# A change to a kernel

A Trainium2 kernel in raw Bass. Each change is traced through the code before it is run; then its result is given, and at the end why.

## The inputs

From the reference program:

~~~python
kernel_name = 'mk_flamingo_gated_d1_seqx_r4_573a83'
~~~

The reference program's inputs, by name, type and shape:

~~~text
x: float32 [16, 128, 256]
ctx_1024: float32 [16, 128, 256]
g_xattn: float32 [1]
g_ffn: float32 [1]
L0_xattn_Wq: float32 [256, 256]
L0_xattn_bq: float32 [256]
L0_xattn_Wk: float32 [256, 256]
L0_xattn_bk: float32 [256]
L0_xattn_Wv: float32 [256, 256]
L0_xattn_bv: float32 [256]
L0_xattn_Wo: float32 [256, 256]
L0_xattn_bo: float32 [256]
L0_ffn_Wg: float32 [256, 16]
L0_ffn_W1: float32 [16, 256, 512]
L0_ffn_b1: float32 [16, 512]
L0_ffn_W11: float32 [16, 256, 512]
L0_ffn_b11: float32 [16, 512]
L0_ffn_W2: float32 [16, 512, 256]
L0_ffn_b2: float32 [16, 256]
L0_ffn_Ws1: float32 [256, 1024]
L0_ffn_bs1: float32 [1024]
L0_ffn_Ws11: float32 [256, 1024]
L0_ffn_bs11: float32 [1024]
L0_ffn_Ws2: float32 [1024, 256]
L0_ffn_bs2: float32 [256]
~~~

## The kernel

This version passes the check below. Parts that the changes do not touch are left out, as marked.

~~~python
from contextlib import ExitStack
import concourse.bass as bass
from concourse import mybir
P = 128
F32 = mybir.dt.float32
F32R = mybir.dt.float32r
I32 = mybir.dt.int32
U32 = mybir.dt.uint32
ALU = mybir.AluOpType
ACT = mybir.ActivationFunctionType
AX = mybir.AxisListType
TILES = 16
D = 256
DC = D // P
CTX = 128
NH = 16
DH = D // NH
HG = P // DH
RT = 2
RH = HG // RT
CW = 2 * DH
E = 16
HID = 512
HC = HID // P
SHID = 1024
SC = SHID // P
HALVES = SHID // HID
EPS = 1e-5
SCALE = DH ** -0.5
PAIRS = TILES // 2
UNITS = 4
TOKENS = TILES * P
TOPK = 2
BLOCKS = (TOPK * TOKENS + E * (P - 1)) // P
ROWS = BLOCKS * P
XBUFS = 4
AHEAD = 6
LOOPED = (BLOCKS - 1 - AHEAD) // 4 * 4
ITEMS = E + 2
USLOTS = 2
WSLOTS = 3
UCOLS = 2 * DC * HID
DCOLS = HC * D
BCOLS = 2 * HID + D
ZROWS = WSLOTS * DCOLS // D
ZDMAS = -(-BLOCKS // ZROWS)
GROUP = 4
PIECES = UNITS * (PAIRS - 4)
GATHERS = 8
NEXT_PIECES = 4
PAD = TILES // 2
EARLY = 2 * (PAIRS - 2)
C_ID, C_TRI, C_ONE, C_HM = 0, P, 2 * P, 3 * P
C_IE = C_HM + HG
C_IB = C_IE + E
C_IT = C_IB + BLOCKS
CONSTS = C_IT + TILES
B_Q, B_K, B_V, B_S1, B_S11 = 0, DC, 2 * DC, 3 * DC, 3 * DC + SC
BIASES = 3 * DC + 2 * SC
def flamingo_layer(nc, x, ctx_t, attn_w, col_bias, bo, g_xattn, g_ffn, w_gate, up_w, down_w, expert_bias,
                   bs2, consts, out):
    es = ExitStack()
    with es:
        def sb(name, shape, dt=F32):
            return es.enter_context(nc.sbuf_tensor(name, shape, dt))
        def sem(name):
            return es.enter_context(nc.semaphore(name))
        sorted_x = nc.dram_tensor("sorted_x", (ROWS, D), F32, kind="Internal").ap()
        sorted_y = nc.dram_tensor("sorted_y", (ROWS, D), F32, kind="Internal").ap()
        big = es.enter_context(nc.psum_tensor("big", [P, 2, 2, 512], F32))
        mid = es.enter_context(nc.psum_tensor("mid", [P, 2, 512], F32))
        work = es.enter_context(nc.psum_tensor("work", [P, 512], F32))
        last = es.enter_context(nc.psum_tensor("last", [P, 512], F32))
# ... lines 74 to 107 left out
        ARENA = 16128
        arena = sb("arena", [P, ARENA])
        taken = [0]
        def part(cols):
            taken[0] += cols
            assert taken[0] <= ARENA, taken[0]
            return arena[:, taken[0] - cols:taken[0]]
# ... lines 115 to 249 left out
        xs_ps = sem("xs_ps")
# ... lines 251 to 263 left out
        z_ps = sem("z_ps")
        z_taken = sem("z_taken")
        bs2_added = sem("bs2_added")
        bs2_ready = sem("bs2_ready")
# ... lines 268 to 275 left out
        def chunk_used(engine, n):
            h, c = divmod(n, HC)
            if c == HC - 1:
                engine.wait_ge(z_ps, TILES + GROUP * (h + 1))
            else:
                engine.wait_ge(gs_used, (HC - 1) * h + c + 1)
        block = es.enter_context(nc.Block())
        LAST = PAIRS - 1
# ... lines 284 to 298 left out
            def load_raw(i):
                sp.dma_start(raw[:, i % 2, :], up_w[i]).then_inc(raw_odd if i % 2 else raw_even, 16)
            def load_down(i):
                done = w_odd if i % 2 else w_even
                sp.dma_start(dring[:, i % WSLOTS, :], down_w[i]).then_inc(done, 16)
                if 0 < i <= E:
                    sp.dma_start(bring[:, i % WSLOTS, :], expert_bias[i - 1].partition_broadcast(P)).then_inc(done, 16)
# ... lines 306 to 316 left out
            def keep_xf(j):
                for b in range(2):
                    sp.wait_ge(xf_ready, 2 * j + b + 1)
                    sp.dma_start(xf_all[:, 2 * j + b, :], xfs[:, b, :]).then_inc(xf_kept, 16)
# ... lines 321 to 347 left out
        def _(pe):
            mm, tr = nc.tensor.matmul, nc.tensor.transpose
            def project_xnT(j, bank=work):
                pe.wait_ge(xn_ready, 2 * j + 2)
                for b in range(2):
                    for c in range(DC):
                        i = tr(bank[:, (2 * c + b) * P:(2 * c + b + 1) * P], xn[:, b, c * P:(c + 1) * P], ident)
                i.then_inc(xnT_ps, 1)
            def project(w, src, done, bank):
                for m in range(DC):
                    for c in range(DC):
                        i = mm(bank[:, m * 2 * P:(m + 1) * 2 * P], wqkvo[:, w, c, m * P:(m + 1) * P], src[:, c, :],
                               start=(c == 0), stop=(c == DC - 1))
                i.then_inc(done, 1)
            def project_k(j):
                pe.wait_ge(ctx_loaded, 16 * j + 16)
                project(1, ctxT, k_ps, work)
            def project_q(j, bank=work):
                pe.wait_ge(xnT_ready, j + 1)
                project(0, xnT, q_ps, bank)
            def project_v(j, bank=work):
                for b in range(2):
                    for c in range(DC):
                        i = mm(bank[:, b * D:(b + 1) * D], ctxT[:, c, b * CTX:(b + 1) * CTX], wqkvo[:, 2, c, :],
                               start=(c == 0), stop=(c == DC - 1))
                i.then_inc(v_ps, 1)
# ... lines 374 to 386 left out
            def transpose_probs(j, u):
                n = 4 * j + u
                pe.wait_ge(probs_ready, n + 1)
                for g in range(2):
                    if not (isinstance(n, int) and n < 1):
                        pe.wait_ge(pt_copied, 2 * n - 1 + g)
                    for h in range(4):
                        i = tr(mid[:, g, h * P:(h + 1) * P], probs[:, u % 2, 4 * g + h, :], ident)
                    i.then_inc(pt_ready, 1)
            def weigh_values(j, u, slot):
                n = 4 * j + u
                pe.wait_ge(v_copied, j + 1)
                if not (isinstance(n, int) and n < 1):
                    pe.wait_ge(heads_copied, n)
                pe.wait_ge(pt_copied, 2 * n + 2)
                for half in range(2):
                    for s in range(P // CW):
                        h = 2 * s + half
                        i = mm(last[s * CW:(s + 1) * CW, 0:P], vpad[:, slot, u, h, :], pT[:, h // 4, h % 4, :],
                               start=(half == 0), stop=(half == 1))
                i.then_inc(av_ready, 1)
            def project_out(j, b, bank=work):
                pe.wait_ge(heads_copied, 4 * j + 2 * b + 2)
                for m in range(DC):
                    i = mm(bank[:, 0:D], outT[:, 2 * b + m, :], wqkvo[:, 3, m, :], start=(m == 0), stop=(m == DC - 1))
                i.then_inc(o_ps, 1)
            def transpose_xf(j):
                pe.wait_ge(xf_ready, 2 * j + 2)
                for b in range(2):
                    for c in range(DC):
                        i = tr(work[:, (2 * c + b) * P:(2 * c + b + 1) * P], xfs[:, b, c * P:(c + 1) * P], ident)
                i.then_inc(xfT_ps, 1)
            def router(j):
                pe.wait_ge(xfT_ready, j + 1)
                for b in range(2):
                    for c in range(DC):
                        i = mm(work[:, b * P:(b + 1) * P], xfT[:, c, b * P:(b + 1) * P], wg_pad[:, c, :],
                               start=(c == 0), stop=(c == DC - 1))
                i.then_inc(lg_ps, 1)
# ... lines 426 to 432 left out
                    elif ahead:
                        scores(j + 1, u - 2)
                    if behind and u == 1:
                        pe.wait_ge(kT_ready, DC * j + 2 * DC) if ahead else pe.wait_ge(o_taken, 2 * j - 1)
                        project_out(j - 1, 1)
                    if ahead and u == 2:
                        pe.wait_ge(qT_ready, DC * j + 2 * DC)
                        project_v(j + 1)
                    if ahead2 and u == 3:
                        pe.wait_ge(xfT_ready, j) if behind else pe.wait_ge(v_copied, j + 2)
                        project_xnT(j + 2)
                    transpose_probs(j, u)
                    if ahead and u == 0:
                        pe.wait_ge(o_taken, 2 * j - 1) if behind else pe.wait_ge(xnT_ready, j + 2)
                        project_k(j + 1)
                    if ahead and u == 1:
                        pe.wait_ge(o_taken, 2 * j) if behind else pe.wait_ge(kT_ready, DC * j + 2 * DC)
                        project_q(j + 1)
                    if behind and u == 2:
                        pe.wait_ge(v_copied, j + 2) if ahead else pe.wait_ge(o_taken, 2 * j)
                        transpose_xf(j - 1)
                    if behind and u == 3:
                        if ahead2:
                            pe.wait_ge(xnT_ready, j + 3)
                        router(j - 1)
                    weigh_values(j, u, slot)
            pe.wait_ge(const_loaded, 16)
            project_xnT(0, mid[:, 0, :])
            pe.wait_ge(qk_w_loaded, 16)
            project_k(0)
            project_q(0, last)
            pe.wait_ge(vo_w_loaded, 16)
            project_v(0, mid[:, 1, :])
            scores(0, 0)
            scores(0, 1)
            pe.wait_ge(kT_ready, DC)
            project_xnT(1)
            pe.wait_ge(v_copied, 1)
            pe.wait_ge(wg_loaded, 16)
            pair(0, 0, True, True, False)
            pair(1, 1, True, True, True)
            with pe.Fori(1, LAST // 2) as i:
                for q in range(2):
                    pair(2 * i + q, q, True, True, True)
            pair(LAST - 1, 0, True, False, True)
            pair(LAST, 1, False, False, True)
            def shared_up(s, c, halves=range(2)):
                h, g = divmod(s, TILES // GROUP)
                n = HC * s + c
                if n >= 2 and 0 in halves:
                    pe.wait_ge(gsh_ready, n - 1)
                slot = (ITEMS - 1) % USLOTS if h else 0
                x_hi = [xfT_hi[:, k, GROUP * P * g:GROUP * P * (g + 1)] for k in range(DC)]
                x_lo = [xfT_lo[:, k, GROUP * P * g:GROUP * P * (g + 1)] for k in range(DC)]
                for w in halves:
                    for k in range(DC):
                        o = (w * DC + k) * HID + c * P
                        w_hi, w_lo = u_hi[:, slot, o:o + P], u_lo[:, slot, o:o + P]
                        mm(big[:, c % 2, w, :], w_hi, x_hi[k], start=(k == 0), stop=False)
                        mm(big[:, c % 2, w, :], w_hi, x_lo[k], start=False, stop=False)
                        i = mm(big[:, c % 2, w, :], w_lo, x_hi[k], start=False, stop=(k == DC - 1))
                if 1 in halves:
                    i.then_inc(sh_ps, 1)
            def shared_ups(s):
                for c in range(HC):
                    shared_up(s, c)
            def shared_down(s, tiles=range(GROUP)):
                slot = (ITEMS - 1) % WSLOTS if s >= TILES // GROUP else 0
                for t in tiles:
                    n = GROUP * s + t
                    if n >= 2:
                        pe.wait_ge(z_taken, n - 1)
                    for c in range(HC):
                        if t == 0:
                            pe.wait_ge(gsh_ready, HC * s + c + 1)
                        i = mm(zbank[t % 2][:, 0:D], gshT[:, s % 2, c, t * P:(t + 1) * P], dring[:, slot, c * D:(c + 1) * D],
                               start=(c == 0), stop=(c == HC - 1))
                    i.then_inc(z_ps, 1)
            pe.wait_ge(lg_taken, LAST)
            project_out(LAST, 0)
            project_out(LAST, 1, last)
            pe.wait_ge(split_done, 1)
            pe.wait_ge(xfT_kept, 2)
            shared_up(0, 0)
            shared_up(0, 1, [0])
            pe.wait_ge(o_taken, 2 * LAST + 2)
            transpose_xf(LAST)
            shared_up(0, 1, [1])
            router(LAST)
            shared_up(0, 2)
            pe.wait_ge(onehots_ready, 1)
            mm(mid[:, 1, 0:E], const[:, C_ONE:C_ONE + P], run[:, 0, PAD + TILES - 1, :], start=True, stop=True).then_inc(totals_ps, 1)
            mm(mid[:, 0, 0:TILES * E], const[:, C_TRI:C_TRI + P], oh[:, PAD:, :].rearrange("p t e -> p (t e)"), start=True, stop=False)
            mm(mid[:, 0, 0:TILES * E], const[:, C_ONE:C_ONE + P], run[:, 0, PAD - 1:PAD + TILES - 1, :].rearrange("p t e -> p (t e)"),
               start=False, stop=True).then_inc(rank_ps, 1)
            shared_up(0, 3)
            pe.wait_ge(xfT_kept, 4)
            shared_up(1, 0)
            shared_up(1, 1)
            shared_up(1, 2)
            shared_up(1, 3)
            pe.wait_ge(w_even, 32)
            shared_down(0)
            pe.wait_ge(xfT_kept, PAIRS)
            shared_ups(2)
            shared_down(1)
            shared_ups(3)
            shared_down(2)
            def item_of(b):
                return pe.value_load(blk_item[0:1, bass.ds(b, 1)], min_val=1, max_val=E)
            def transpose_rows(b, q):
                pe.wait_ge(xs_loaded[q], 4 * (b - q) + 16)
                if not (isinstance(b, int) and b < 1):
                    pe.wait_ge(xsT_ready, b)
                for c in range(DC):
                    i = tr(work[:, c * P:(c + 1) * P], xs[:, q, c * P:(c + 1) * P], ident)
                i.then_inc(xs_ps, 1)
            def up(b, p):
                item = item_of(b)
                slot = pe.snap(item % USLOTS)
                pe.wait_ge(split_done, pe.snap(item + 1))
                pe.wait_ge(w_even, pe.snap(32 * (item // 2) + 32))
                pe.wait_ge(w_odd, pe.snap(32 * ((item + 1) // 2)))
                pe.wait_ge(xsT_ready, b + 1)
                if not (isinstance(b, int) and b < 2):
                    pe.wait_ge(h_taken, b - 1)
                for w in range(2):
                    for k in range(DC):
                        o = (w * DC + k) * HID
                        x_hi, x_lo = xsT_hi[:, p, k * P:(k + 1) * P], xsT_lo[:, p, k * P:(k + 1) * P]
                        mm(big[:, p, w, :], x_hi, u_hi[:, slot, o:o + HID], start=(k == 0), stop=False)
                        mm(big[:, p, w, :], x_hi, u_lo[:, slot, o:o + HID], start=False, stop=False)
                        i = mm(big[:, p, w, :], x_lo, u_hi[:, slot, o:o + HID], start=False, stop=(k == DC - 1))
                i.then_inc(up_ps, 1)
            def transpose_hidden(b, p):
                pe.wait_ge(g_ready, b + 1)
                if not (isinstance(b, int) and b < 1):
                    pe.wait_ge(gT_ready, b)
                for c in range(HC):
                    i = tr(mid[:, 0, c * P:(c + 1) * P], gg[:, p, c * P:(c + 1) * P], ident)
                i.then_inc(gt_ps, 1)
            def down(b, p):
                slot = pe.snap(item_of(b) % WSLOTS)
                pe.wait_ge(gT_ready, b + 1)
                if not (isinstance(b, int) and b < 1):
                    pe.wait_ge(y_ready, b)
                for c in range(HC):
                    i = mm(mid[:, 1, 0:D], gT[:, p, c, :], dring[:, slot, c * D:(c + 1) * D], start=(c == 0), stop=(c == HC - 1))
                i.then_inc(down_ps, 1)
            pe.wait_ge(table_ready, 1)
            pe.wait_ge(rank_taken, 1)
            pe.wait_ge(z_taken, 3 * GROUP)
            def slot(n, q, rows, ahead):
                p = q % 2
                if ahead:
                    up(n + 1, 1 - p)
                if rows:
                    transpose_rows(n + 3, (q + 3) % XBUFS)
                transpose_hidden(n, p)
                down(n - 1, 1 - p)
            transpose_rows(0, 0)
            shared_down(3, range(1))
            transpose_rows(1, 1)
            up(0, 0)
            pe.wait_ge(xsT_ready, 2)
            shared_down(3, range(1, GROUP))
            pe.wait_ge(z_taken, 4 * GROUP)
            transpose_rows(2, 2)
            up(1, 1)
            transpose_rows(3, 3)
            transpose_hidden(0, 0)
            for n in range(1, 5):
                slot(n, n % XBUFS, True, True)
            with pe.Fori(1, LOOPED // 4) as i:
                for q in range(1, 5):
                    slot(4 * i + q, q % XBUFS, True, True)
            for n in range(LOOPED + 1, BLOCKS - 1):
                slot(n, n % XBUFS, n + 3 < BLOCKS, True)
            pe.wait_ge(h_taken, BLOCKS)
            pe.wait_ge(split_done, ITEMS)
            shared_up(4, 0)
            transpose_hidden(BLOCKS - 1, (BLOCKS - 1) % 2)
            down(BLOCKS - 2, BLOCKS % 2)
            shared_up(4, 1)
            down(BLOCKS - 1, (BLOCKS - 1) % 2)
            def last_down(n):
                h, c = divmod(n, HC)
                pe.wait_ge(gs_lo_ready, n + 1)
                if n == 0:
                    pe.wait_ge(d_split, 1)
                    pe.wait_ge(g_ready, BLOCKS)
                    pe.wait_ge(xsT_ready, BLOCKS)
                    pe.wait_ge(gT_ready, BLOCKS)
                    pe.wait_ge(y_ready, BLOCKS)
                for t in range(GROUP):
                    if c == 0 and h > 0:
                        pe.wait_ge(z_taken, TILES + GROUP * (h - 1) + t + 1)
                    g_hi, g_lo = gs_hi[:, n % 2, t * P:(t + 1) * P], gs_lo[:, n % 2, t * P:(t + 1) * P]
                    w_hi, w_lo = d_hi[:, c * D:(c + 1) * D], d_lo[:, c * D:(c + 1) * D]
                    mm(last_bank[t][:, 0:D], g_hi, w_hi, start=(c == 0), stop=False)
                    mm(last_bank[t][:, 0:D], g_hi, w_lo, start=False, stop=False)
                    i = mm(last_bank[t][:, 0:D], g_lo, w_hi, start=False, stop=(c == HC - 1))
                    if c == HC - 1:
                        i.then_inc(z_ps, 1)
                    elif t == GROUP - 1:
                        i.then_inc(gs_used, 1)
            for n in range(2, 4 * HC):
                shared_up(4 + n // HC, n % HC)
                last_down(n - 2)
            last_down(4 * HC - 2)
            last_down(4 * HC - 1)
        @block.scalar
        def _(act):
            act.wait_ge(gate_in_loaded, 32)
            nc.scalar.activation(tanh_g[:, :], gates_in[:, :], ACT.Tanh).then_inc(tanh_ready, 1)
            def exps(j, u):
                n = 4 * j + u
                act.wait_ge(negmax_ready, n + 1)
                if not (isinstance(n, int) and n < 2):
                    act.wait_ge(pt_ready, 2 * n - 2)
                for h in range(HG):
                    i = nc.scalar.activation(probs[:, u % 2, h, :], big[:, u % 2, h // 4, (h % 4) * CTX:(h % 4 + 1) * CTX],
                                             ACT.Exp, bias=nmax[:, u % 2, h:h + 1], accum_out=rsum[:, u % 2, h:h + 1])
                i.then_inc(exps_done, 1)
            def copy_probs(j, u):
                n = 4 * j + u
                if not (isinstance(n, int) and n < 1):
                    act.wait_ge(av_ready, n)
                for g in range(2):
                    act.wait_ge(pt_ready, 2 * n + g + 1)
                    nc.scalar.activation(pT[:, g, :, :].rearrange("p h q -> p (h q)"), mid[:, g, :], ACT.Copy) \
                        .then_inc(pt_copied, 1)
            def copy_heads(j, u):
                n = 4 * j + u
                act.wait_ge(av_ready, n + 1)
                nc.scalar.activation(outT[:, u, :], last[:, 0:P], ACT.Identity, bias=bias[:, B_V + u % 2:B_V + u % 2 + 1]) \
                    .then_inc(heads_copied, 1)
            def load_context(j):
                act.wait_ge(v_ps, j)
                act.dma_start(ctxT, ctx_t[j]).then_inc(ctx_loaded, 16)
            def pair(j, ahead, ahead2):
                for u in range(UNITS):
                    copy_probs(j, u)
                    if u < 2:
                        exps(j, u + 2)
                    elif ahead:
                        exps(j + 1, u - 2)
                    copy_heads(j, u)
                    if u == 2 and ahead2:
                        load_context(j + 2)
            act.wait_ge(bias_loaded, 16)
            load_context(1)
            exps(0, 0)
            exps(0, 1)
            pair(0, True, True)
            with act.Fori(1, LAST - 1) as j:
                pair(j, True, True)
            pair(LAST - 1, True, False)
            pair(LAST, False, False)
            act.wait_ge(raw_odd, 16)
            for n in range(NEXT_PIECES):
                part = slice(n * UCOLS // NEXT_PIECES, (n + 1) * UCOLS // NEXT_PIECES)
                nc.scalar.activation(u_hi[:, 1, part], raw_first[:, part], ACT.Copy).then_inc(next_hi, 1)
            def shared_silu(s, c):
                n = HC * s + c
                o = B_S1 + HC * (s // (TILES // GROUP)) + c
                act.wait_ge(sh_ps, n + 1)
                if n >= 2:
                    act.wait_ge(gsh_ready, n - 1)
                nc.scalar.activation(sil[:, c % 2, :], big[:, c % 2, 0, :], ACT.Silu, bias=bias[:, o:o + 1]) \
                    .then_inc(silu_ready, 1)
            for s in range(4):
                for c in range(HC):
                    shared_silu(s, c)
            act.wait_ge(gate_exp_in, 1)
            nc.scalar.activation(gtmp[:, 1, :], gtmp[:, 0, :], ACT.Exp).then_inc(gate_exp, 1)
            def silu(b, p):
                act.wait_ge(h1_ready, b + 1)
                if isinstance(b, int) and b < 1:
                    act.wait_ge(z_taken, 4 * GROUP - 1)
                else:
                    act.wait_ge(g_ready, b)
                nc.scalar.activation(last[:, :], hb1[:, p, :], ACT.Silu).then_inc(s_ready, 1)
            def copy_hidden(b, p):
                act.wait_ge(gt_ps, b + 1)
                if not (isinstance(b, int) and b < 2):
                    act.wait_ge(down_ps, b - 1)
                nc.scalar.activation(gT[:, p, :, :].rearrange("p c n -> p (c n)"), mid[:, 0, :], ACT.Copy).then_inc(gT_ready, 1)
            def load_rows(b, q):
                act.wait_ge(xs_ps, b - XBUFS + 1)
                act.dma_start(xs[:, q, :], sorted_x[bass.ds(b * P, P), :]).then_inc(xs_loaded[q], 16)
            def store_rows(b, p):
                act.wait_ge(y_ready, b + 1)
                act.dma_start(sorted_y[bass.ds(b * P, P), :], ysb[:, p, :]).then_inc(y_st_odd if p else y_st_even, 16)
            def slot(n, q, rows, store, ahead):
                if rows:
                    load_rows(n + AHEAD, (q + AHEAD) % XBUFS)
                if ahead:
                    silu(n + 1, 1 - q % 2)
                copy_hidden(n, q % 2)
                if store:
                    store_rows(n - 2, q % 2)
            act.wait_ge(scattered, 16 * TILES * TOPK)
            load_rows(4, 0)
            load_rows(5, 1)
            silu(0, 0)
            load_rows(6, 2)
            silu(1, 1)
            copy_hidden(0, 0)
            for n in range(1, 5):
                slot(n, n % XBUFS, True, n > 1, True)
            with act.Fori(1, LOOPED // 4) as i:
                for q in range(1, 5):
                    slot(4 * i + q, q % XBUFS, True, True, True)
            for n in range(LOOPED + 1, BLOCKS):
                slot(n, n % XBUFS, n + AHEAD < BLOCKS, True, n + 1 < BLOCKS)
            def round_hidden(n):
                h, c = divmod(n, HC)
                act.wait_ge(gsh_ready, TILES + n + 1)
                if n >= 2:
                    chunk_used(act, n - 2)
                nc.scalar.activation(gs_hi[:, n % 2, :], gshT[:, h % 2, c, :], ACT.Copy).then_inc(gs_hi_ready, 1)
            for n in range(4 * HC):
                shared_silu(4 + n // HC, n % HC)
                if n < 2:
                    store_rows(BLOCKS - 2 + n, (BLOCKS + n) % 2)
                round_hidden(n)
            for t in range(TILES):
                act.wait_ge(combined, t + 1)
                act.wait_ge(z_taken, TILES + t + 1)
                act.dma_start(out[:, t, :], x_all[:, t, :]).then_inc(stored, 16)
            act.wait_ge(stored, 16 * TILES)
        @block.vector
        def _(dve):
# ... lines 767 to 769 left out
            def link(ins):
                links[0] += 1
                ins.then_inc(dve_step, 1)
                dve.wait_ge(dve_step, base[0] + links[0])
            def carry():
                v.memset(carrier[:, :], 0.0)
            def norm_var(src, mv, ve, b, done):
                carry()
                link(v.bn_stats(stats[:, b, :], src))
                carry()
                link(v.bn_aggr(mv[:, b, :], stats[:, b, :]))
                v.tensor_scalar(ve[:, b:b + 1], mv[:, b, 1:2], EPS, None, ALU.add).then_inc(done, 1)
            def ln1_stats(j, b):
                norm_var(x_all[:, 2 * j + b, :], mv1, ve1, b, ln1_var)
            def ln1_apply(j, b):
                dve.wait_ge(ln1_rstd, 2 * j + b + 1)
                if not (isinstance(j, int) and j < 1):
                    dve.wait_ge(xnT_ps, j)
                v.tensor_scalar(xn[:, b, :], x_all[:, 2 * j + b, :], mv1[:, b, 0:1], rs1[:, b:b + 1],
                                ALU.subtract, ALU.mult).then_inc(xn_ready, 1)
            def add_attention(j, b, bank=work):
                n = 2 * j + b
                dve.wait_ge(o_ps, n + 1)
                dve.wait_ge(x_biased, j + 1)
                v.scalar_tensor_tensor(out=x_all[:, n, :], in0=bank[:, 0:D], scalar=tanh_g[:, 0:1], in1=x_all[:, n, :],
                                       op0=ALU.mult, op1=ALU.add).then_inc(o_taken, 1)
            def ln2_stats(j, b):
                n = 2 * j + b
                dve.wait_ge(o_taken, n + 1)
                norm_var(x_all[:, n, :], mv2, ve2, b, ln2_var)
            def ln2_apply(j, b):
                n = 2 * j + b
                dve.wait_ge(ln2_rstd, n + 1)
                if not (isinstance(j, int) and j < 1):
                    dve.wait_ge(xf_kept, 32 * j)
                v.tensor_scalar(xfs[:, b, :], x_all[:, n, :], mv2[:, b, 0:1], rs2[:, b:b + 1],
                                ALU.subtract, ALU.mult).then_inc(xf_ready, 1)
            def row_max(j, u):
                n = 4 * j + u
                dve.wait_ge(scores_ready, n + 1)
                v.reduce_max(nmax[:, u % 2, :], big[:, u % 2, :, :].rearrange("p a (h k) -> p (a h) k", k=CTX), AX.X,
                             negate=True).then_inc(negmax_ready, 1)
            def row_inv(j, u):
                n = 4 * j + u
                dve.wait_ge(exps_done, n + 1)
                if not (isinstance(n, int) and n < 2):
                    dve.wait_ge(probs_ready, n - 1)
                v.reciprocal(rinv[:, u % 2, :], rsum[:, u % 2, :]).then_inc(rinv_ready, 1)
            def copy_xnT(j, bank=work):
                dve.wait_ge(xnT_ps, j + 1)
                if not (isinstance(j, int) and j < 1):
                    dve.wait_ge(q_ps, j)
                v.tensor_copy(xnT.rearrange("p c n -> p (c n)"), bank[:, :]).then_inc(xnT_ready, 1)
            def copy_k(j):
                dve.wait_ge(k_ps, j + 1)
                if not (isinstance(j, int) and j < 1):
                    dve.wait_ge(kblk_ready, 4 * j)
                for m in range(DC):
                    v.tensor_scalar(kT[:, m, :], work[:, m * 2 * P:(m + 1) * 2 * P], bias[:, B_K + m:B_K + m + 1], None, ALU.add) \
                        .then_inc(kT_ready, 1)
            def copy_q(j, bank=work):
                dve.wait_ge(q_ps, j + 1)
                if not (isinstance(j, int) and j < 1):
                    dve.wait_ge(scores_ready, 4 * j)
                for m in range(DC):
                    v.tensor_scalar(qT[:, m, :], bank[:, m * 2 * P:(m + 1) * 2 * P], bias[:, B_Q + m:B_Q + m + 1], SCALE,
                                    ALU.add, ALU.mult).then_inc(qT_ready, 1)
            def copy_v(j, slot, bank=work):
                dve.wait_ge(v_ps, j + 1)
                if not (isinstance(j, int) and j < 2):
                    dve.wait_ge(av_ready, 4 * j - 4)
                v.tensor_copy(vpad[:, slot, :, :, :].rearrange("p u (s a) (b c) -> p (u s) (a b) c", a=2, b=2)[:, :, 0::3, :],
                              bank[:, :].rearrange("p (s a c) -> p s a c", a=2, c=DH)).then_inc(v_copied, 1)
            def copy_xfT(j):
                dve.wait_ge(xfT_ps, j + 1)
                if not (isinstance(j, int) and j < 1):
                    dve.wait_ge(lg_ps, j)
                    dve.wait_ge(xfT_kept, j)
                v.tensor_copy(xfT[:, :, :].rearrange("p c n -> p (c n)"), work[:, :]).then_inc(xfT_ready, 1)
            def choose_copy(j):
                dve.wait_ge(lg_ps, j + 1)
                v.tensor_copy(logits[:, :, :], work[:, 0:2 * P].rearrange("p (b e) -> p b e", b=2)[:, :, 0:E]) \
                    .then_inc(lg_taken, 1)
# ... lines 853 to 867 left out
            def marks(first, end):
                return v.tensor_tensor(oh[:, PAD + first:PAD + end, :], chosen[:, 0, first:end, :], chosen[:, 1, first:end, :], ALU.add)
            def count_early():
                link(marks(0, EARLY))
                src, cur, step = oh, 1, 1
                while step < EARLY:
                    link(v.tensor_tensor(run[:, cur, PAD:PAD + EARLY, :], src[:, PAD:PAD + EARLY, :],
                                         src[:, PAD - step:PAD + EARLY - step, :], ALU.add))
                    src, cur, step = run[:, cur], 1 - cur, 2 * step
                assert cur == 1
            def count(j):
                link(marks(2 * j, 2 * j + 2))
                for t in (2 * j, 2 * j + 1):
                    ins = v.tensor_tensor(run[:, 0, PAD + t, :], run[:, 0, PAD + t - 1, :], oh[:, PAD + t, :], ALU.add)
                    if t < TILES - 1:
                        link(ins)
                return ins
# ... lines 885 to 887 left out
                        count_early()
                    if behind and u < 2:
                        add_attention(j - 1, u)
                    if ahead2 and u == 3:
                        copy_xnT(j + 2)
                    if u < 2:
                        row_max(j, u + 2)
                    elif ahead:
                        row_max(j + 1, u - 2)
                    if u < UNITS - 1:
                        row_inv(j, u + 1)
                    elif ahead:
                        row_inv(j + 1, 0)
                    if behind and u < 2:
                        ln2_stats(j - 1, u)
                    if ahead2 and u == 0:
                        ln1_stats(j + 2, 0)
                    if ahead and u < 2:
                        (copy_k, copy_q)[u](j + 1)
                    if ahead2 and u == 1:
                        ln1_stats(j + 2, 1)
                    if behind and u < 2:
                        ln2_apply(j - 1, u)
                    if ahead2 and u == 1:
                        ln1_apply(j + 2, 0)
                    if ahead and u == 2:
                        copy_v(j + 1, 1 - slot)
                    if ahead2 and u == 2:
                        ln1_apply(j + 2, 1)
                    if behind and u == 2:
                        copy_xfT(j - 1)
                    if behind and u == 3:
                        choose_copy(j - 1)
                        choose(j - 1)
            v.memset(oh[:, 0:PAD, :], 0.0)
            v.memset(run[:, :, 0:PAD, :], 0.0)
            v.memset(pre[:, :, :], 0.0)
            v.memset(mhalf[:, :], -0.5).then_inc(half_ready, 1)
            v.memset(wg_pad[:, :, :], 0.0).then_inc(wg_zero, 1)
            v.memset(vpad, 0.0).then_inc(vpad_zero, 1)
            dve.wait_ge(x_head_loaded, 16)
            for b in range(2):
                ln1_stats(0, b)
            for b in range(2):
                ln1_apply(0, b)
            copy_xnT(0, mid[:, 0, :])
            dve.wait_ge(x_next_loaded, 16)
            for b in range(2):
                ln1_stats(1, b)
            dve.wait_ge(bias_loaded, 16)
            copy_k(0)
            copy_q(0, last)
            dve.wait_ge(vpad_zero, 1)
            copy_v(0, 0, mid[:, 1, :])
            row_max(0, 0)
            for b in range(2):
                ln1_apply(1, b)
            row_max(0, 1)
            copy_xnT(1)
            row_inv(0, 0)
            dve.wait_ge(x_loaded, 16)
            dve.wait_ge(tanh_ready, 1)
            pair(0, 0, True, False, True)
            pair(1, 1, True, True, True)
            before = links[0]
            LINKS = 2 * (2 * 2 + 2 * 2 + 4)
            with dve.Fori(1, LAST // 2) as i:
                base[0] = (i - 1) * LINKS
                for q in range(2):
                    pair(2 * i + q, q, True, True, True)
            assert links[0] - before == LINKS, links[0] - before
            base[0] = (LAST // 2 - 2) * LINKS
            pair(LAST - 1, 0, True, True, False)
            pair(LAST, 1, False, True, False)
            def copy_rows(b, p):
                dve.wait_ge(xs_ps, b + 1)
                if not (isinstance(b, int) and b < 2):
                    dve.wait_ge(up_ps, b - 1)
                v.tensor_copy(xsT_hi[:, p, :], work[:, 0:D]).then_inc(rows_hi, 1)
                dve.wait_ge(rows_hi, b + 1)
                v.tensor_tensor(xsT_lo[:, p, :], work[:, 0:D], xsT_hi[:, p, :], ALU.subtract).then_inc(xsT_ready, 1)
            def shared_hidden(s, chunks):
                for c in chunks:
                    n = HC * s + c
                    o = B_S11 + HC * (s // (TILES // GROUP)) + c
                    dve.wait_ge(silu_ready, n + 1)
                    if 2 <= s < 6:
                        dve.wait_ge(z_ps, GROUP * (s - 1))
                    v.scalar_tensor_tensor(out=gshT[:, s % 2, c, :], in0=big[:, c % 2, 1, :], scalar=bias[:, o:o + 1],
                                           in1=sil[:, c % 2, :], op0=ALU.add, op1=ALU.mult).then_inc(gsh_ready, 1)
            def add_shared(s, tiles=range(GROUP)):
                h, g = divmod(s, TILES // GROUP)
                for t in tiles:
                    n = GROUP * s + t
                    tile = GROUP * g + t
                    dve.wait_ge(z_ps, n + 1)
                    if h > 0 and g > 1:
                        dve.wait_ge(combined, GROUP * (g + 1))
                    bank = last_bank[t] if h > 0 else zbank[t % 2]
                    v.scalar_tensor_tensor(out=x_all[:, tile, :], in0=bank[:, 0:D], scalar=tanh_g[:, 1:2],
                                           in1=x_all[:, tile, :], op0=ALU.mult, op1=ALU.add).then_inc(z_taken, 1)
                    dve.wait_ge(z_taken, n + 1)
            for b in range(2):
                add_attention(LAST, b, last if b else work)
                ln2_stats(LAST, b)
            count(LAST - 1)
            for b in range(2):
                ln2_apply(LAST, b)
            shared_hidden(0, [0])
            copy_xfT(LAST)
            shared_hidden(0, [1])
            choose_copy(LAST)
            choose(LAST)
            count(LAST).then_inc(onehots_ready, 1)
            v.tensor_tensor(gtmp[:, 0, :], top2[:, 1, :], top2[:, 0, :], ALU.subtract).then_inc(gate_exp_in, 1)
            shared_hidden(0, [2])
            def r3(i):
                return rt[:, i, :].rearrange("p (t e) -> p t e", t=TILES)
            ROUND = float(1 << 23)
            AT = E // 2
            dve.wait_ge(totals_ps, 1)
            link(v.tensor_scalar(cnt[:, 0, :], mid[:, 1, 0:E], P / 2 - 0.5, 1.0 / P, ALU.add, ALU.mult))
            link(v.tensor_scalar(cnt[:, 1, :], cnt[:, 0, :], ROUND, None, ALU.add))
            link(v.tensor_scalar(pre[:, 0, AT:], cnt[:, 1, :], -ROUND, 1.0, ALU.add, ALU.max))
            cur, step = 0, 1
            while step < E:
                link(v.tensor_tensor(pre[:, 1 - cur, AT:], pre[:, cur, AT:], pre[:, cur, AT - step:AT + E - step], ALU.add))
                cur, step = 1 - cur, 2 * step
            ends, starts = pre[:, cur, AT:], pre[:, cur, AT - 1:AT + E - 1]
            dve.wait_ge(rank_ps, 1)
            ins = v.scalar_tensor_tensor(out=r3(0), in0=starts.unsqueeze(1).to_broadcast([P, TILES, E]), scalar=float(P),
                                         in1=mid[:, 0, 0:TILES * E].rearrange("p (t e) -> p t e", t=TILES), op0=ALU.mult, op1=ALU.add)
            ins.then_inc(rank_taken, 1)
            shared_hidden(0, [3])
            dve.wait_ge(rank_taken, 1)
            prod = rt[:, 1:1 + TOPK, :].rearrange("p k (t e) -> p k t e", t=TILES)
            link(v.tensor_tensor(prod, chosen[:, :, :, :], r3(0).unsqueeze(1).to_broadcast([P, TOPK, TILES, E]), ALU.mult))
            link(v.tensor_reduce(pos_f[:, :, :].rearrange("p k t -> p (k t)"), prod.rearrange("p k t e -> p (k t) e"), AX.X, ALU.add))
            v.tensor_copy(pos[:, :, :], pos_f[:, :, :]).then_inc(pos_ready, 1)
            shared_hidden(1, [0])
            v.tensor_copy(blk_end[:, :], ends)
            link(v.tensor_tensor(blk_cmp[:, :, :], ends.unsqueeze(1).to_broadcast([P, BLOCKS, E]),
                                 const[:, C_IB:C_IB + BLOCKS].unsqueeze(2).to_broadcast([P, BLOCKS, E]), ALU.is_le))
            link(v.tensor_reduce(blk_f[:, :], blk_cmp[:, :, :], AX.X, ALU.add))
            v.tensor_scalar(blk_item[:, :], blk_f[:, :], float(E - 1), 1.0, ALU.min, ALU.add).then_inc(table_ready, 1)
            def next_lo(n):
                part = slice(n * UCOLS // NEXT_PIECES, (n + 1) * UCOLS // NEXT_PIECES)
                dve.wait_ge(next_hi, n + 1)
                return v.tensor_tensor(u_lo[:, 1, part], raw_first[:, part], u_hi[:, 1, part], ALU.subtract)
            next_lo(0)
            for n in range(1, NEXT_PIECES):
                shared_hidden(1, [n])
                ins = next_lo(n)
            ins.then_inc(split_done, 1)
            dve.wait_ge(w_even, 32)
            add_shared(0)
            shared_hidden(2, range(HC))
            add_shared(1)
            shared_hidden(3, range(HC))
            add_shared(2)
            copy_rows(0, 0)
            add_shared(3, range(1))
            copy_rows(1, 1)
            dve.wait_ge(gate_exp, 1)
            link(v.tensor_scalar(gtmp[:, 2, :], gtmp[:, 1, :], 1.0, None, ALU.add))
            link(v.reciprocal(gtmp[:, 0, :], gtmp[:, 2, :]))
            link(v.tensor_scalar(gate[:, 0, :], gtmp[:, 0, :], tanh_g[:, 1:2], None, ALU.mult))
            v.tensor_tensor(gate[:, 1, :], gate[:, 0, :], gtmp[:, 1, :], ALU.mult).then_inc(gates_ready, 1)
            def slot_of(b):
                item = dve.value_load(blk_item[0:1, bass.ds(b, 1)], min_val=1, max_val=E)
                return dve.snap(item % WSLOTS)
            def add_biases(b, p):
                slot = slot_of(b)
                dve.wait_ge(up_ps, b + 1)
                if not (isinstance(b, int) and b < 2):
                    dve.wait_ge(s_ready, b - 1)
                    dve.wait_ge(g_ready, b - 1)
                v.tensor_tensor(hb1[:, p, :], big[:, p, 0, :], bring[:, slot, 0:HID], ALU.add).then_inc(h1_ready, 1)
                v.tensor_tensor(hb11[:, p, :], big[:, p, 1, :], bring[:, slot, HID:2 * HID], ALU.add).then_inc(h_taken, 1)
            def hidden(b, p):
                dve.wait_ge(s_ready, b + 1)
                dve.wait_ge(h_taken, b + 1)
                if not (isinstance(b, int) and b < 2):
                    dve.wait_ge(gt_ps, b - 1)
                v.tensor_tensor(gg[:, p, :], last[:, :], hb11[:, p, :], ALU.mult).then_inc(g_ready, 1)
            def add_out_bias(b, p):
                slot = slot_of(b)
                dve.wait_ge(down_ps, b + 1)
                if not (isinstance(b, int) and b < 2):
                    dve.wait_ge(y_st_odd if p else y_st_even, 8 * (b - p))
                v.tensor_tensor(ysb[:, p, :], mid[:, 1, 0:D], bring[:, slot, 2 * HID:BCOLS], ALU.add).then_inc(y_ready, 1)
            dve.wait_ge(table_ready, 1)
            def slot(n, q, rows, ahead):
                p = q % 2
                if ahead:
                    add_biases(n + 1, 1 - p)
                if rows:
                    copy_rows(n + 3, 1 - p)
                if ahead:
                    hidden(n + 1, 1 - p)
                add_out_bias(n - 1, 1 - p)
            add_biases(0, 0)
            add_shared(3, range(1, GROUP))
            copy_rows(2, 0)
            hidden(0, 0)
            add_biases(1, 1)
            copy_rows(3, 1)
            hidden(1, 1)
            for n in range(1, 5):
                slot(n, n % XBUFS, True, True)
            with dve.Fori(1, LOOPED // 4) as i:
                for q in range(1, 5):
                    slot(4 * i + q, q % XBUFS, True, True)
            for n in range(LOOPED + 1, BLOCKS):
                slot(n, n % XBUFS, n + 3 < BLOCKS, n + 1 < BLOCKS)
            def keep_rest(n):
                h, c = divmod(n, HC)
                dve.wait_ge(gs_hi_ready, n + 1)
                v.tensor_tensor(gs_lo[:, n % 2, :], gshT[:, h % 2, c, :], gs_hi[:, n % 2, :], ALU.subtract).then_inc(gs_lo_ready, 1)
            shared_hidden(4, [0])
            add_out_bias(BLOCKS - 1, (BLOCKS - 1) % 2)
            keep_rest(0)
            shared_hidden(4, [1])
            def combine(t):
                n, yg = t % GATHERS, yg_b if t >= GATHERS else yg_a
                dve.wait_ge(gathered[t // GROUP], 32 * GROUP)
                link(v.scalar_tensor_tensor(out=x_all[:, t, :], in0=yg[:, n, 0, :], scalar=gate[:, 0, t:t + 1], in1=x_all[:, t, :],
                                            op0=ALU.mult, op1=ALU.add))
                v.scalar_tensor_tensor(out=x_all[:, t, :], in0=yg[:, n, 1, :], scalar=gate[:, 1, t:t + 1], in1=x_all[:, t, :],
                                       op0=ALU.mult, op1=ALU.add).then_inc(combined, 1)
            dve.wait_ge(gates_ready, 1)
            dve.wait_ge(bs2_added, TILES // GROUP)
            keep_rest(1)
            tiles_at = {6: (0, 1), 7: (2, 3), 9: (4, 5), 11: (6, 7), 12: (8, 9, 10), 13: (11,), 14: (12, 13), 15: (14, 15)}
            for n in range(2, 4 * HC):
                h, c = divmod(n, HC)
                shared_hidden(4 + h, [c])
                if n == 9:
                    keep_rest(n)
                    add_shared(3 + h)
                for t in tiles_at.get(n, ()):
                    combine(t)
                if n != 9:
                    keep_rest(n)
                if h > 0 and c == 1 and n != 9:
                    add_shared(3 + h)
            add_shared(7)
        @block.gpsimd
        def _(pool):
            g = nc.gpsimd
            def rstd1(j, b):
                pool.wait_ge(ln1_var, 2 * j + b + 1)
                if not (isinstance(j, int) and j < 1):
                    pool.wait_ge(xn_ready, 2 * j)
                g.tensor_tensor(rs1[:, b:b + 1], ve1[:, b:b + 1], mhalf[:, :], ALU.pow).then_inc(ln1_rstd, 1)
            def rstd2(j, b):
                pool.wait_ge(ln2_var, 2 * j + b + 1)
                if not (isinstance(j, int) and j < 1):
                    pool.wait_ge(xf_ready, 2 * j)
                g.tensor_tensor(rs2[:, b:b + 1], ve2[:, b:b + 1], mhalf[:, :], ALU.pow).then_inc(ln2_rstd, 1)
            def spread_keys(j, u):
                b, m = divmod(u, 2)
                n = 4 * j + u
                if u < DC:
                    pool.wait_ge(kT_ready, DC * j + u + 1)
                if not (isinstance(n, int) and n < 2):
                    pool.wait_ge(scores_ready, n - 1)
                g.tensor_tensor(kblk[:, u % 2, :, :],
                                kT[:, m, b * CTX:(b + 1) * CTX].unsqueeze(1).to_broadcast([P, RH, CTX]),
                                head_mask[:, :].unsqueeze(2).to_broadcast([P, RH, CTX]), ALU.mult) \
                    .then_inc(kblk_ready, 1)
            def bias_x(j):
                pool.wait_ge(xn_ready, 2 * j + 2)
                rows = x_all[:, bass.ds(2 * j, 2), :]
                g.tensor_tensor(rows, rows, bo_g.unsqueeze(1).to_broadcast([P, 2, D]), ALU.add).then_inc(x_biased, 1)
            def normalise(j, u):
                n = 4 * j + u
                pool.wait_ge(rinv_ready, n + 1)
                g.tensor_tensor(probs[:, u % 2, :, :], probs[:, u % 2, :, :],
                                rinv[:, u % 2, :].unsqueeze(2).to_broadcast([P, HG, CTX]), ALU.mult).then_inc(probs_ready, 1)
            def keep_xfT(j):
                pool.wait_ge(xfT_ready, j + 1)
                part = bass.ds(2 * P * j, 2 * P)
                g.tensor_tensor(xfT_hi[:, :, part], xfT[:, :, :], const[:, C_ONE:C_ONE + 1].unsqueeze(2).to_broadcast([P, DC, 2 * P]),
                                ALU.mult).then_inc(xfT_hi_kept, 1)
                pool.wait_ge(xfT_hi_kept, j + 1)
                g.tensor_tensor(xfT_lo[:, :, part], xfT[:, :, :], xfT_hi[:, :, part], ALU.subtract).then_inc(xfT_kept, 1)
            def split(before, source, slot, part, parts):
                n = bass.ds(part * (UCOLS // parts), UCOLS // parts)
                g.tensor_copy(u_hi[:, slot, n], source[:, n]).then_inc(hi_done, 1)
                pool.wait_ge(hi_done, before + 1)
                ins = g.tensor_tensor(u_lo[:, slot, n], source[:, n], u_hi[:, slot, n], ALU.subtract)
                if isinstance(part, int) and part == parts - 1:
                    ins.then_inc(split_done, 1)
            def pair(j, ahead, behind, ahead2, split_first=None):
                for u in range(UNITS):
                    if u == 0:
                        spread_keys(j, UNITS - 1)
                    elif ahead:
                        spread_keys(j + 1, u - 1)
                    if u < UNITS - 1:
                        normalise(j, u + 1)
                    elif ahead:
                        normalise(j + 1, 0)
                    if behind and u < 2:
                        rstd2(j - 1, u)
                    if ahead2 and u == 1:
                        for b in range(2):
                            rstd1(j + 2, b)
                    if u == 2:
                        bias_x(j)
                    if behind and u == 3:
                        keep_xfT(j - 1)
                    if split_first == 0:
                        pool.wait_ge(raw_first_loaded, 16)
                        split(UNITS * (j - 2) + u, raw_first, 0, UNITS * (j - 2) + u, PIECES)
            pool.wait_ge(half_ready, 1)
            g.memset(dring[:, :, :], 0.0).then_inc(xs_zero, 1)
            for b in range(2):
                rstd1(0, b)
            for b in range(2):
                rstd1(1, b)
            pool.wait_ge(const_loaded, 16)
            g.tensor_tensor(head_mask[:, :], const[:, C_HM:C_HM + RH], const[:, C_HM + RH:C_HM + HG], ALU.add).then_inc(mask_ready, 1)
            pool.wait_ge(mask_ready, 1)
            spread_keys(0, 0)
            spread_keys(0, 1)
            spread_keys(0, 2)
            pool.wait_ge(bo_loaded, 16)
            pool.wait_ge(tanh_ready, 1)
            g.tensor_tensor(bo_g, bo_bc, tanh_g[:, 0:1].to_broadcast([P, D]), ALU.mult).then_inc(bo_ready, 1)
            normalise(0, 0)
            pool.wait_ge(bo_ready, 1)
            pair(0, True, False, True)
            pair(1, True, True, True)
            with pool.Fori(2, LAST - 2) as j:
                pair(j, True, True, True, 0)
            pair(LAST - 2, True, True, True, 0)
            pair(LAST - 1, True, True, False)
            pair(LAST, False, True, False)
            for b in range(2):
                rstd2(LAST, b)
            keep_xfT(LAST)
            pool.wait_ge(pos_ready, 1)
            pool.wait_ge(xf_kept, 16 * TILES)
            pool.wait_ge(zeroed, 16 * ZDMAS)
            for t in range(TILES):
                for k in range(TOPK):
                    g.indirect_dma_start(out=sorted_x, out_offset=bass.IndirectOffsetOnAxis(ap=pos[:, k, t:t + 1], axis=0),
                                         in_=xf_all[:, t, :], in_offset=None).then_inc(scattered, 16)
                if t % GROUP == GROUP - 1:
                    pool.wait_ge(scattered, 16 * TOPK * (t + 1))
            pool.wait_ge(raw_even, 16)
            pool.wait_ge(sh_ps, HC * TILES // GROUP)
            pool.wait_ge(split_done, 2)
            split(PIECES, raw[:, 0, :], 0, 0, 1)
            pool.wait_ge(table_ready, 1)
            def split_expert(i, slot):
                pool.wait_ge(raw_odd if slot else raw_even, 8 * i + (8 if slot else 0))
                end = pool.value_load(blk_end[0:1, bass.ds(i - USLOTS - 1, 1)], min_val=1, max_val=BLOCKS)
                pool.wait_ge(up_ps, end)
                g.tensor_tensor(pool_mark[:, :], mhalf[:, :], mhalf[:, :], ALU.mult)
                split(PIECES + i - 2, raw[:, slot, :], slot, 0, 1)
# ... lines 1251 to 1256 left out
            pool.wait_ge(bs2_ready, 1)
            pool.wait_ge(z_taken, TILES)
            for t in range(0, TILES, GROUP):
                rows = x_all[:, t:t + GROUP, :]
# ... lines 1261 to 1276 left out
def kernel(x, ctx_1024, g_xattn, g_ffn, L0_xattn_Wq, L0_xattn_bq, L0_xattn_Wk, L0_xattn_bk, L0_xattn_Wv, L0_xattn_bv,
# ... lines 1278 to 1282 left out
    def rows(w):
        w = np.asarray(w)
        return w.reshape(w.shape[0] // P, P, w.shape[1]).transpose(1, 0, 2)
    def cols(v):
        return np.asarray(v).reshape(-1, P).T
    attn_w = np.stack([rows(np.asarray(w).T) for w in (L0_xattn_Wq, L0_xattn_Wk, L0_xattn_Wv, L0_xattn_Wo)], axis=1)
    col_bias = np.concatenate([cols(v) for v in (L0_xattn_bq, L0_xattn_bk, L0_xattn_bv, L0_ffn_bs1, L0_ffn_bs11)], axis=1)
    def expert_rows(w):
        w = np.asarray(w)
        return w.reshape(E, w.shape[1] // P, P, w.shape[2]).transpose(0, 2, 1, 3).reshape(E, P, -1)
# ... lines 1293 to 1318 left out
    for name, a in ins.items():
        arrays[f"{name}_dram"] = a = np.ascontiguousarray(a)
        args.append(nc.dram_tensor(f"{name}_dram", a.shape, mybir.dt.from_np(a.dtype), kind="ExternalInput").ap())
    args.append(nc.dram_tensor("out_dram", (P, TILES, D), F32, kind="ExternalOutput").ap())
# ... lines 1323 to 1326 left out
~~~

## The check

Each version is built for the chip and then run in the instruction-level simulator with its race detector on. The run must end, and the outputs must be finite and agree with the reference within bounds. A version can fail by a data race, a semaphore race, a deadlock, NaN or inf, wrong values, a read of memory that it has not written, or a refusal by the build. The simulator fills memory that was never written with NaN and refuses most reads of bytes that still belong to an earlier tile. The race detector takes semaphore waits and drains, with what follows from them, as order. Queue order serves between TensorE's matmuls and transposes, except in the row-tile case below; on another engine it does not order a compute instruction's write after an earlier compute instruction's read, whatever the distance. It also counts as data races, when nothing orders them, two engines on one PSUM bank and 32-partition quadrant, reads included; two matmuls from different row tiles of one tiling mode into one bank and quadrant; and two Pool instructions in which different Q7 cores both read or both write the same 16 partitions, the cores being counted from each operand's start partition. A wait on an engine's compute instruction covers its earlier compute instructions. Most reads of SBUF or PSUM bytes last written under another tensor's name are refused, padding included.

## Change 1, to the kernel above

~~~diff
--- before.py
+++ after.py
@@ -590,12 +590,13 @@
                     transpose_rows(n + 3, (q + 3) % XBUFS)
                 transpose_hidden(n, p)
                 down(n - 1, 1 - p)
+            shared_down(3, range(2))
             transpose_rows(0, 0)
-            shared_down(3, range(1))
+            shared_down(3, range(2, 3))
             transpose_rows(1, 1)
             up(0, 0)
             pe.wait_ge(xsT_ready, 2)
-            shared_down(3, range(1, GROUP))
+            shared_down(3, range(3, GROUP))
             pe.wait_ge(z_taken, 4 * GROUP)
             transpose_rows(2, 2)
             up(1, 1)
@@ -1045,8 +1046,9 @@
             add_shared(1)
             shared_hidden(3, range(HC))
             add_shared(2)
+            add_shared(3, range(2))
             copy_rows(0, 0)
-            add_shared(3, range(1))
+            add_shared(3, range(2, 3))
             copy_rows(1, 1)
             dve.wait_ge(gate_exp, 1)
             link(v.tensor_scalar(gtmp[:, 2, :], gtmp[:, 1, :], 1.0, None, ALU.add))
@@ -1087,7 +1089,7 @@
                     hidden(n + 1, 1 - p)
                 add_out_bias(n - 1, 1 - p)
             add_biases(0, 0)
-            add_shared(3, range(1, GROUP))
+            add_shared(3, range(3, GROUP))
             copy_rows(2, 0)
             hidden(0, 0)
             add_biases(1, 1)
~~~

### Trace

1. The diff, in order.
   - PE: `shared_down(3, range(2))` now precedes `transpose_rows(0, 0)`. Tile t=2 sits between the two row transposes and t=3 comes after `pe.wait_ge(xsT_ready, 2)`. It touches `zbank[0]`, `zbank[1]`, `work`, `z_ps`, `z_taken` and `xs_ps`.
   - DVE: `add_shared(3, range(2))` now precedes `copy_rows(0, 0)`, and t=2 lies between the row copies.
   - DVE: after `add_biases(0, 0)` only t=3 is left.

2. Counts. The PE parts cover t = 0,1 / 2 / 3, so n = 12, 13, 14, 15, each once. The DVE parts match. `z_ps` and `z_taken` still reach 16, and later waits such as `TILES + GROUP * (h + 1)` are unaffected.

3. Can the new order deadlock?
   - PE at n=12 needs `z_taken` 11 and at n=13 needs 12; `pe.wait_ge(z_taken, 3 * GROUP)` has already given 12.
   - DVE takes n=12 and 13 at `z_ps` 13 and 14, then waits in `copy_rows(0, 0)` for `xs_ps` 1.
   - PE issues `transpose_rows(0, 0)` once `xs_loaded[0]` is 16, then n=14 on `z_taken` 13.
   - DVE gives `xsT_ready` 1 and takes n=14 (`z_taken` 15). PE transposes rows 1 and DVE gives `xsT_ready` 2.
   - `up(0, 0)` then `add_biases(0, 0)` follow; n=15 needs `z_taken` 14, and DVE takes it to 16.
   - No cycle appears in these printed lines.

4. Which banks are `zbank`? The definition is left out, but the printed waits constrain it. PSUM is full: `big` 4 banks, `mid` 2, `work` 1, `last` 1, which is the eight that the Trainium skill's PSUM page gives.
   - `silu(0, 0)` writes `last` after `act.wait_ge(z_taken, 4 * GROUP - 1)`, i.e. 15, covering n=14 but not n=15. So `last` serves the even tiles, `zbank[0]`.
   - For odd tiles `big` is out: `shared_up` and `up` use all four of its banks, and `up(0, 0)` is issued with a z tile pending.
   - Between `mid` and `work`: before the change, the first odd tile of group 3 (n=13) came only after `pe.wait_ge(xsT_ready, 2)`, and `transpose_rows(2, 2)` only after `pe.wait_ge(z_taken, 4 * GROUP)`. The first has DVE finished with rows 1 in `work`; the second has n=15 taken before `work` is written again. For `mid` neither wait would protect anything at that place. The single even tile between the two row transposes fits as well.
   - So `zbank[1]` is, by strong inference, `work`.

5. Question: is n=13 read before `work` is overwritten? PE now does, for t=1, four matmuls into `zbank[1][:, 0:D]` with `z_ps` to 14, then at once `transpose_rows(0, 0)`:
   - its wait is `pe.wait_ge(xs_loaded[q], 4 * (b - q) + 16)` = 16;
   - the other wait is skipped by `if not (isinstance(b, int) and b < 1)`;
   - it writes `work[:, c * P:(c + 1) * P]` for c = 0, 1, columns 0 to 255.

   DVE reads `bank[:, 0:D]`, the same 256 columns, for n=13 after `dve.wait_ge(z_ps, n + 1)` = 14 and signals `z_taken` 14. No PE wait on `z_taken` 14 stands before that transpose. The next one is in `shared_down` at t=3, two steps too late.

6. Does `xs_loaded[0]` order it by another route? The loads of rows 0 to 3 are left out. Their data come from the scatters, which follow `pos_ready`, incremented by DVE long before group 3. Nothing printed makes the load wait for `z_taken` 14. Queue order keeps PE's two writes in sequence, but it does not hold PE back for a DVE read. The PSUM page warns that TensorE writing and VectorE reading one bank and quadrant at once collide, so even disjoint columns would not help.

7. n=14: PE writes `last` after `z_taken` 13, so n=12 has been read. This closes. ACT's `silu(0, 0)` at `z_taken` 15 still covers n=14.

8. n=15: it writes `work` after `xsT_ready` 2, so both row copies are done, and its own wait `z_taken` 14 covers n=13. `transpose_rows(2, 2)` is held by 16. This closes too.

9. `copy_rows(0, 0)` waits `xs_ps` 1, after both transposes, so its own data is right. The damage is limited to n=13, whose product may be replaced by transposed rows. The values could therefore be wrong too, but the unordered pair is met first. The forecast is a data race on `work` between `transpose_rows(0, 0)` on PE and the read of tile 13 in `add_shared(3, range(2))` on DVE. The remaining doubt lies in the omitted `zbank` definition and row loads.

Verdict before the run: it fails with a data race (chance of passing: 4 in 100).

### Result

The version failed with a data race.

~~~text
PsumBankConflict: PSUM bank conflict (core 0): DVE READ(work) and the earlier PE WRITE(work) both use PSUM bank 6, partitions 0-31, and nothing orders them: the earlier instruction is PE instruction #1053 and engine DVE is only synchronized with PE instructions through #1051.
Prior Instruction I-1679 :  PE Matmult out=[dt.float32@work_set+128:[[512, 128], [1, 128]]] in=[dt.float32@const_set:[[471, 128], [1, 128]], dt.float32@arena_set+9344:[[16128, 128], [1, 128]]] start_tensor_calc=True stop_tensor_calc=True is_transpose=True tile_size=(128, 128) tile_position=(0, 0)  update:S[xs_ps]++1
Current Instruction I-5730 : DVE TensorScalarPtr wait:S[z_ps]>=14 out=[dt.float32@x_all_set+3328:[[4096, 128], [1, 256]]] in=[dt.float32@work_set:[[512, 128], [1, 256]], dt.float32@tanh_g_set+1:[[2, 128], [1, 1]], dt.float32@x_all_set+3328:[[4096, 128], [1, 256]]] op0=AluOpType.mult reverse0=False op1=AluOpType.add reverse1=False apply_transpose=False is_tensor_scalar_addr=False is_scalar_tensor_tensor=True is_tensor_tensor_scan=False negate_second_output=False  update:S[z_taken]++1
~~~

## Trying a fix

Step 5 found this: PE #1053, the `xs_ps` transpose at `work` column 128, races DVE's `z_ps` 14 read for tile 13 (`x_all` offset 3328 = 13 * 256); DVE's knowledge ends at #1051. PE needs `z_taken` 14 before `transpose_rows(0, 0)`.

~~~diff
--- before.py
+++ after.py
@@ -592,4 +592,5 @@
                 down(n - 1, 1 - p)
             shared_down(3, range(2))
+            pe.wait_ge(z_taken, 3 * GROUP + 2)
             transpose_rows(0, 0)
             shared_down(3, range(2, 3))
~~~

The wait for 3 * GROUP + 2 = 14 puts DVE's read of tile 13 before both transposes write `work`. DVE reaches 14 in `add_shared(3, range(2))`, ahead of `copy_rows(0, 0)`, and needs only `z_ps` 14, so no cycle forms. No increment changes. Tiles 14 and 15 keep their own waits. The small remaining risk is a second fault in the left-out loads or bank definitions. Chance of passing: 94 in 100.

The patched version passed the check.

The run confirms that `z_taken` 14 closes the race and that the wait ends; the patched version was not run on a chip. The patch cures the fault without excess order: it gives up the overlap of `transpose_rows(0, 0)` with DVE's read of tile 13, which was the fault itself, and what PE issues after that transpose, tile 14 among it, waits behind it in the queue. The change's new tile order stays, and the pass exposes no second fault in the left-out loads or bank definitions.

## Why change 1 failed

The Trainium skill's PSUM page decides the case: TensorE and VectorE may not touch one bank and quadrant together; the chip does not stall but raises `PSUM_COLLISION`, and colliding reads mostly return wrong data. A chip would be exposed too (not run). Before the change, the odd tiles of group 3 came after `pe.wait_ge(xsT_ready, 2)`, and `pe.wait_ge(z_taken, 4 * GROUP)` held `transpose_rows(2, 2)` back until they were read.

The trace in hindsight. Step 5 decided it, and its wait values and columns hold on a recount. Step 4 inferred that `zbank[1]` is `work`, and the message confirms it; its exclusion of `mid` was only suggestive. Step 6 rested on the unseen row loads, and the message settles that nothing orders the pair. The run stopped at the race, so it did not reach the wrong values that step 9 held possible; the patched version's wait removes that risk too.

To carry over. When a matmul group is moved ahead of another PE write into the same PSUM bank and quadrant, check that a wait, on the reader's semaphore or on one that follows from it, orders the other engine's last read there before that write, since the waits at the old position do not move with it.
